# A change to a kernel

A Trainium2 kernel in raw Bass. Each change is traced through the code before it is run; then its result is given, and at the end why.

## The inputs

From the reference program:

~~~python
kernel_name = 'mk_conv_preact_d1_conv_nchw256_r2_d849b3'
_drawn_inputs = setup_inputs
def setup_inputs(seed: int=0):
    np.random.seed(seed)
    _w = jnp.asarray
    def _rec_inputs():
        import jax
        import jax.numpy as jnp
        _gk = jax.random.key(seed)
        x = -0.0002091 + 1 * jax.random.normal(jax.random.fold_in(_gk, 1), (32, 128, 56, 56), jnp.float32)
        return x
    x = _rec_inputs()
    def _L0_conv_setup():
        import jax, jax.numpy as jnp
        import numpy as np
        THRESHOLD = 0.05
        def _quantize(weight, Wp, Wn):
            max_val = jnp.max(jnp.abs(weight))
            safe_max = jnp.where(max_val > 0, max_val, jnp.ones_like(max_val))
            w_norm = jnp.where(max_val > 0, weight / safe_max, weight)
            delta = THRESHOLD * jnp.max(jnp.abs(w_norm))
            tern = jnp.where(w_norm > delta, 1.0, jnp.where(w_norm < -delta, -1.0, 0.0)).astype(weight.dtype)
            wq = jnp.where(tern > 0, Wp[0] * tern, jnp.where(tern < 0, Wn[0] * tern, tern))
            return wq
        key = jax.random.key(seed)
        k1, k2, k3 = jax.random.split(key, 3)
        x = jax.random.normal(k1, (32, 128, 56, 56), dtype=jnp.float32)
        weight = jax.random.normal(k2, (128, 128, 3, 3), dtype=jnp.float32) * 0.05
        bias = jax.random.normal(k3, (128,), dtype=jnp.float32) * 0.01
        Wp = jnp.ones((1,), dtype=jnp.float32)
        Wn = jnp.ones((1,), dtype=jnp.float32)
        return {'x': x, 'weight': weight, 'bias': bias, 'Wp': Wp, 'Wn': Wn}
    _L0_conv_all = _L0_conv_setup()
    _L0_conv_in = {k: v for k, v in _L0_conv_all.items() if k in ('weight', 'bias', 'Wp', 'Wn')}
    del _L0_conv_all
    return {'x': x, 'L0_conv_weight': _L0_conv_in['weight'], 'L0_conv_bias': _L0_conv_in['bias'], 'L0_conv_Wp': _L0_conv_in['Wp'], 'L0_conv_Wn': _L0_conv_in['Wn']}
def setup_inputs(seed=0):
    import zlib
    import numpy as np
    out = dict(_drawn_inputs(seed))
    spreads = {}
    factors = {'L0_conv_bias': 174.019}
    for name, (base, spread) in spreads.items():
        noise = np.random.default_rng([zlib.crc32(name.encode()), seed]).standard_normal(out[name].shape)
        drawn = base * np.exp(spread * noise) if base else spread * noise
        out[name] = jnp.asarray(drawn.astype(out[name].dtype))
    for name, factor in factors.items():
        out[name] = (out[name] * factor).astype(out[name].dtype)
    return out
~~~

## The kernel

This version passes the check below. Parts that the changes do not touch are left out, as marked.

~~~python
from contextlib import ExitStack
import concourse.bass as bass
from concourse import mybir
P = 128
GROUPS = 32
EPS = 1e-5
THRESHOLD = 0.05
NORM_SCALE = 256.0
VAR_SCALE = (NORM_SCALE / 2) ** -2
X_BUFS = 4
HALVES = 2
C, D, A, B = range(4)
EVEN, ODD = range(2)
BANKS = 4
VAR_COL, MEAN_COL = 510, 511
HI, LO = range(2)
PSUM_BANK = 512
WARM_UP = 6
TURNS = (0.5, -0.5, -1.0)
ALU = mybir.AluOpType
ACT = mybir.ActivationFunctionType
F16 = mybir.dt.float16
F32 = mybir.dt.float32
I32 = mybir.dt.int32
AX_X = mybir.AxisListType.X
def conv_preact_kernel(nc, x, weight, bias, wp, wn, out):
    N_IMG, CH, H, W = x.shape
    TAPS = 3
    PAIRS = W // 2
    ROWS = H // HALVES
    COLS = ROWS * PAIRS
    BANK_ROWS = H // BANKS
    BANK_COLS = BANK_ROWS * PAIRS
    FIRST_ROWS = ROWS + 1
    GROUP_N = CH // GROUPS * H * W
# ... lines 36 to 40 left out
    with ExitStack() as ctx:
        def sb(name, shape, dt=F32):
            return ctx.enter_context(nc.sbuf_tensor(name, shape, dt))
        def sem(name):
            return ctx.enter_context(nc.semaphore(name))
        x_sb = [sb(f"x{b}", [P, H, W]) for b in range(X_BUFS)]
        plane = [sb(f"plane{j}", [P, H, PAIRS]) for j in range(4)]
        other_c = sb("other_c", [P, H, PAIRS])
        parts = sb("parts", [P, 2, 4, 2, H, PAIRS], F16)
        c_sb = sb("c_sb", [P, BANKS, BANK_ROWS, PAIRS])
# ... lines 51 to 59 left out
        group_mean = sb("group_mean", [P, P])
# ... lines 61 to 70 left out
        eps_sb = sb("eps_sb", [P, 1])
        neg_eps_sb = sb("neg_eps_sb", [P, 1])
        root_of_zero = sb("root_of_zero", [P, 1])
        out_scale = sb("out_scale", [P, 2, 2])
        sums = sb("sums", [P, X_BUFS, 2])
        first_sum = sb("first_sum", [P, 1])
        negmean = sb("negmean", [P, X_BUFS])
        neg2mean = sb("neg2mean", [P, X_BUFS])
        neg_var = sb("neg_var", [P, X_BUFS])
        std = sb("std", [P, X_BUFS])
        rstd0 = sb("rstd0", [P, X_BUFS])
        newton = sb("newton", [P, X_BUFS])
        norm_scale = sb("norm_scale", [P, X_BUFS])
        even_ps = ctx.enter_context(nc.psum_tensor("even_rows", [P, BANKS * PSUM_BANK], F32))
        odd_ps = ctx.enter_context(nc.psum_tensor("odd_rows", [P, BANKS * PSUM_BANK], F32))
        STATS_BANK = (BANKS - 1) * PSUM_BANK
        var_ps = odd_ps[:, STATS_BANK + VAR_COL:STATS_BANK + VAR_COL + 1]
        stats_ps = odd_ps[:, STATS_BANK + VAR_COL:STATS_BANK + MEAN_COL + 1]
        mean_ps = odd_ps[:, STATS_BANK + MEAN_COL:STATS_BANK + MEAN_COL + 1]
        def product_ps(odd, b0=0, b1=BANKS):
            banks = (odd_ps if odd else even_ps)[:].rearrange("p (b c) -> p b c", c=PSUM_BANK)
            return banks[:, b0:b1, 0:BANK_COLS].rearrange("p b (r w) -> p b r w", w=PAIRS)
# ... lines 93 to 113 left out
        sum_ready = sem("sum_ready")
        mean_summed = sem("mean_summed")
        negmean_ready = sem("negmean_ready")
        sumsq_ready = sem("sumsq_ready")
        var_summed = sem("var_summed")
        var_ready = sem("var_ready")
        std_ready = sem("std_ready")
        rstd_ready = sem("rstd_ready")
        newton_ready = sem("newton_ready")
        scale_of_x_ready = sem("scale_of_x_ready")
        edges_ready = sem("edges_ready")
        plane_ready = [sem(f"plane_ready{j}") for j in range(4)]
        hi_ready = [sem(f"hi_ready{j}") for j in range(4)]
        lo_ready = [sem(f"lo_ready{j}") for j in range(4)]
        product_done = [sem(f"product_done{j}") for j in range(4)]
        c_ready = sem("c_ready")
        d_ready = sem("d_ready")
        even_done = sem("even_done")
# ... lines 132 to 138 left out
        def wait(eng, s, value):
            if not (isinstance(value, int) and value <= 0):
                eng.wait_ge(s, value)
# ... lines 142 to 147 left out
            def count(self, per=1, plus=0):
                return self.q * (per * X_BUFS) + (self.j * per + plus)
            def half(self, h, per=1, plus=0):
                return self.count(HALVES * per, h * per + plus)
        def slots(p, eng, emit, ahead=3):
# ... lines 153 to 166 left out
        def plane_of(img, j):
            return other_c if j == C and img.pair else plane[j]
        def sum_of(img):
            k = (img.buf - 1) % X_BUFS
            return sums[:, k, 1:2]
        def b_slice(img):
            return slice(img.buf, img.buf + 1)
        def part(img, j, which):
            return parts[:, img.pair, j, which]
        def first_rows(t, h):
            return t[:, h * FIRST_ROWS:FIRST_ROWS + h * (H - FIRST_ROWS), :]
# ... lines 178 to 255 left out
        def _(pool):
# ... lines 257 to 272 left out
            def run(p):
                def difference_b(img, h):
                    rows = slice(h * ROWS, (h + 1) * ROWS)
                    even = columns(x_sb[img.buf], EVEN)
                    ins = nc.gpsimd.tensor_tensor(plane[B][:, rows, 0:PAIRS - 1], even[:, rows, 0:PAIRS - 1],
                                                  even[:, rows, 1:], ALU.subtract)
                    if h:
                        ins.then_inc(plane_ready[B], 1)
                def first_half_b(img, now):
                    pool.wait_ge(x_loaded[img.buf], img.turn * 32 + 32)
                    wait(pool, lo_ready[B], img.count())
                    if now:
                        wait(pool, product_done[A], now.half(1, 1, 1))
                        if now.j:
                            pool.wait_ge(lo_ready[C], img.count(plus=1))
                    else:
                        pool.wait_ge(var_ready, img.count(plus=1))
                    difference_b(img, 0)
                def second_half_b(img, prev):
                    if prev:
                        wait(pool, product_done[B], prev.half(1, 1, 1))
                        pool.wait_ge(lo_ready[D], img.count(plus=1))
                    else:
                        pool.wait_ge(plane_ready[A], img.count(plus=1))
                    difference_b(img, 1)
                def add_residual(img, h):
                    written = img.count(plus=1)
                    if not isinstance(written, int):
                        written = pool.to_reg(written)
                    pool.wait_ge(consts_ready, 2 + len(TURNS))
                    pool.wait_ge(even_done, written)
                    pool.wait_ge(odd_done, written)
                    y = y_sb[img.buf][:, ROWS * h:ROWS * (h + 1), :].rearrange("p h w -> p (h w)")
                    of = (out_dram if p else x_dram)[img.count(plus=-p * N_IMG)][:, h * 2 * COLS:(h + 1) * 2 * COLS]
                    pool.dma_start(y, of, accum_op=ALU.add).then_inc(residual_added[img.buf][h], 16)
                def emit(prev, now, nxt, far):
                    if now:
                        second_half_b(now, prev)
                    if prev and now:
                        add_residual(prev, 0)
                        if nxt or p:
                            add_residual(prev, 1)
                    if nxt:
                        first_half_b(nxt, now)
                slots(p, pool, emit)
            run(0)
            pool.wait_ge(flag_ready, 1)
            with pool.If(pool.value_load(differ[0:1, 0:1], min_val=0, max_val=1) != 0):
                run(1)
        @block.scalar
        def _(act):
# ... lines 324 to 329 left out
            def run(p):
                def copy_c(img):
                    if p == 0:
                        act.wait_ge(scale_ready, 1)
                        act.wait_ge(bias_loaded, 16)
                    act.wait_ge(product_done[C], img.half(HALVES - 1, 1, 1))
                    wait(act, odd_done, img.count())
                    nc.scalar.activation(c_sb[:], product_ps(EVEN), ACT.Identity, bias=(no_bias if p else bias_sb)[:, 0:1],
                                         scale=out_scale[:, p, 0:1]).then_inc(c_ready, 1)
                def copy_d(img):
                    act.wait_ge(product_done[D], img.half(HALVES - 1, 1, 1))
                    wait(act, even_done, img.count())
                    nc.scalar.activation(d_sb[:], product_ps(ODD), ACT.Identity, bias=(no_bias if p else bias_sb)[:, 0:1],
                                         scale=out_scale[:, p, 1:2]).then_inc(d_ready, 1)
                def make_hi(img, j):
                    act.wait_ge(scale_of_x_ready, img.count(plus=1))
                    act.wait_ge(plane_ready[j], img.count(plus=1))
                    if j in (A, B):
                        act.wait_ge(edges_ready, img.count(plus=1))
                    wait(act, product_done[j], img.count(HALVES, -HALVES))
                    nc.scalar.activation(part(img, j, HI), plane_of(img, j)[:], ACT.Copy,
                                         scale=norm_scale[:, b_slice(img)]).then_inc(hi_ready[j], 1)
                def centre(img):
                    act.wait_ge(sum_ready, img.count(plus=1))
                    act.wait_ge(negmean_ready, img.count(plus=1))
                    c = plane_of(img, C)
                    nc.scalar.activation(c[:], c[:], ACT.Identity,
                                         bias=neg2mean[:, b_slice(img)]).then_inc(plane_ready[C], 1)
                def make_first_hi(img):
                    act.wait_ge(scale_of_x_ready, img.count(plus=1))
                    act.wait_ge(plane_ready[C], img.count(plus=1))
                    wait(act, product_done[C], img.count(HALVES, -HALVES))
                    for h, ready in ((0, half_hi_ready), (1, hi_ready[C])):
                        nc.scalar.activation(first_rows(part(img, C, HI), h), first_rows(plane_of(img, C), h), ACT.Copy,
                                             scale=norm_scale[:, b_slice(img)]).then_inc(ready, 1)
                def take_mean(img):
                    if img.j in (0, 2, 3):
                        act.wait_ge(mean_summed, 3 * p + max(img.j, 1))
                    else:
                        act.wait_ge(var_summed, img.count())
                    b = b_slice(img)
                    nc.scalar.activation(neg2mean[:, b], mean_ps, ACT.Copy, scale=2.0)
                    nc.scalar.activation(negmean[:, b], mean_ps, ACT.Copy).then_inc(negmean_ready, 1)
                def edges(img):
                    act.wait_ge(negmean_ready, img.count(plus=1))
                    for j in (A, B):
                        wait(act, lo_ready[j], img.count())
                    xs, bias = x_sb[img.buf], negmean[:, b_slice(img)]
                    nc.scalar.activation(plane[A][:, :, 0], xs[:, :, 1], ACT.Identity, bias=bias)
                    nc.scalar.activation(plane[B][:, :, PAIRS - 1], xs[:, :, W - 2], ACT.Identity,
                                         bias=bias).then_inc(edges_ready, 1)
                def sum_squares(img):
                    act.wait_ge(negmean_ready, img.count(plus=1))
                    nc.scalar.activation(junk[:], x_sb[img.buf][:].rearrange("p h w -> p (h w)"), ACT.Square,
                                         bias=negmean[:, b_slice(img)],
                                         accum_out=sums[:, img.buf, 0:1]).then_inc(sumsq_ready, 1)
                def root(img):
                    act.wait_ge(var_summed, img.count(plus=1))
                    variance(img)
                    nc.scalar.activation(std[:, b_slice(img)], var_ps, ACT.Sqrt, bias=eps_sb[:],
                                         scale=-VAR_SCALE).then_inc(std_ready, 1)
                def variance(img):
                    nc.scalar.activation(neg_var[:, b_slice(img)], var_ps, ACT.Identity, bias=neg_eps_sb[:],
                                         scale=VAR_SCALE).then_inc(var_ready, 1)
                def emit(prev, now, nxt, far):
                    first_slot, second_slot = not now and not prev, now and not prev
                    third_slot = prev and prev.j == 0
                    if first_slot:
                        take_mean(nxt)
                        sum_squares(nxt)
# ... lines 400 to 413 left out
                        make_hi(nxt, C)
                        make_hi(nxt, D)
                        edges(nxt)
                    elif third_slot:
                        take_mean(nxt)
                        sum_squares(nxt)
                        copy_c(now)
                        make_hi(now, A)
                        root(nxt)
                        make_hi(now, B)
                        copy_d(now)
                        centre(nxt)
                        make_hi(nxt, C)
                        take_mean(far)
                        centre(far)
                        make_hi(nxt, D)
                        edges(nxt)
                        make_hi(nxt, A)
                        sum_squares(far)
                    elif now:
                        make_hi(now, B)
                        if nxt and prev.j != 1:
                            centre(nxt)
                        if nxt:
                            root(nxt)
                        if far:
                            take_mean(far)
                        copy_c(now)
                        copy_d(now)
                        if nxt:
                            make_hi(nxt, C)
                            make_hi(nxt, D)
                            edges(nxt)
                            make_hi(nxt, A)
                        if far:
                            sum_squares(far)
                slots(p, act, emit)
            run(0)
            act.wait_ge(flag_ready, 1)
            with act.If(act.value_load(differ[0:1, 0:1], min_val=0, max_val=1) != 0):
                for h in range(HALVES):
                    act.wait_ge(y_stored[1][h], N_IMG // X_BUFS * 16)
                act.dma_start(w_raw, weight.rearrange("o i h w -> o (i h w)")).then_inc(w_loaded, 16)
                run(1)
        @block.vector
        def _(dve):
# ... lines 460 to 493 left out
            def run(p):
# ... lines 495 to 502 left out
                def make_c(img):
                    dve.wait_ge(x_loaded[img.buf], img.turn * 32 + 32)
                    wait(dve, lo_ready[C], img.count(plus=-1))
                    xs = x_sb[img.buf]
                    nc.vector.scalar_tensor_tensor(plane_of(img, C)[:], columns(xs, EVEN), 1.0, columns(xs, ODD), ALU.mult, ALU.add,
                                                   accum_out=sum_of(img)).then_inc(sum_ready, 1)
# ... lines 509 to 529 left out
                def make_d(img):
                    plane_free(img, D)
                    xs = x_sb[img.buf]
                    nc.vector.tensor_tensor(plane[D][:], columns(xs, ODD), columns(xs, EVEN),
                                            ALU.subtract).then_inc(plane_ready[D], 1)
                def make_a(img):
                    plane_free(img, A)
                    odd = columns(x_sb[img.buf], ODD)
                    nc.vector.tensor_tensor(plane[A][:, :, 1:], odd[:, :, 1:], odd[:, :, 0:PAIRS - 1],
                                            ALU.subtract).then_inc(plane_ready[A], 1)
                def first_rstd(img):
                    b = b_slice(img)
                    dve.wait_ge(std_ready, img.count(plus=1))
                    nc.vector.reciprocal(rstd0[:, b], std[:, b]).then_inc(rstd_ready, 1)
                def newton_factor(img):
                    b = b_slice(img)
                    dve.wait_ge(rstd_ready, img.count(plus=1))
                    nc.vector.tensor_scalar(newton[:, b], rstd0[:, b], rstd0[:, b], neg_var[:, b],
                                            ALU.mult, ALU.mult).then_inc(newton_ready, 1)
                def scale_of_x(img):
                    b = b_slice(img)
                    dve.wait_ge(newton_ready, img.count(plus=1))
                    nc.vector.tensor_scalar(norm_scale[:, b], newton[:, b], 3.0, rstd0[:, b],
                                            ALU.add, ALU.mult).then_inc(scale_of_x_ready, 1)
                def rstd_of_x(img):
                    first_rstd(img)
                    newton_factor(img)
                    scale_of_x(img)
                def make_lo(img, j):
                    dve.wait_ge(hi_ready[j], img.count(plus=1))
                    nc.vector.scalar_tensor_tensor(part(img, j, LO), plane_of(img, j)[:], norm_scale[:, b_slice(img)],
                                                   part(img, j, HI), ALU.mult, ALU.subtract).then_inc(lo_ready[j], 1)
                def make_first_lo(img):
                    for h, hi, lo in ((0, half_hi_ready, half_lo_ready), (1, hi_ready[C], lo_ready[C])):
                        dve.wait_ge(hi, p + 1 if h == 0 else img.count(plus=1))
                        nc.vector.scalar_tensor_tensor(first_rows(part(img, C, LO), h), first_rows(plane_of(img, C), h),
                                                       norm_scale[:, b_slice(img)], first_rows(part(img, C, HI), h),
                                                       ALU.mult, ALU.subtract).then_inc(lo, 1)
                def output_rows(img, odd):
                    prod, other, ready, done = ((A, d_sb, d_ready, even_done), (B, c_sb, c_ready, odd_done))[odd]
                    dve.wait_ge(product_done[prod], img.half(HALVES - 1, 1, 1))
                    dve.wait_ge(ready, img.count(plus=1))
                    for h in range(HALVES):
                        wait(dve, y_stored[img.buf][h], img.turn * 16)
                    nc.vector.scalar_tensor_tensor(columns_of(y_sb[img.buf], 0, BANKS, odd), product_ps(odd),
                                                   out_scale[:, p, 0:1], other[:], ALU.mult, ALU.add).then_inc(done, 1)
# ... lines 576 to 588 left out
                def last_output_rows(img, b0, b1, odd, done):
                    prod, other = ((A, d_sb), (B, c_sb))[odd]
                    if b1 % 2:
                        dve.wait_ge(last_bank_done[odd], p + 1)
                    else:
                        dve.wait_ge(product_done[prod], img.half(b1 // 2 - 1, 1, 1))
                    dve.wait_ge(last_residual, 4 * p + 2 * (b0 // 2) + odd + 1)
                    wait(dve, y_stored[img.buf][b0 // 2], img.turn * 16)
                    nc.vector.scalar_tensor_tensor(columns_of(y_sb[img.buf], b0, b1, odd), product_ps(odd, b0, b1), out_scale[:, p, 0:1], other[:, b0:b1],
                                                   ALU.mult, ALU.add).then_inc(done, 1)
                def emit(prev, now, nxt, far):
                    first_slot, second_slot = not now and not prev, now and not prev
                    third_slot = prev and prev.j == 0
                    if first_slot:
                        if p == 0:
                            local_max()
# ... lines 605 to 625 left out
                        make_lo(nxt, C)
                        make_c(far)
                        make_lo(nxt, D)
                    elif now and nxt:
                        output_rows(prev, ODD)
                        if third_slot:
                            make_a(now)
                        if far:
                            make_c(far)
                        make_lo(now, A)
                        first_rstd(nxt)
                        make_d(nxt)
                        newton_factor(nxt)
                        make_lo(now, B)
                        scale_of_x(nxt)
                        make_a(nxt)
                        make_lo(nxt, C)
                        output_rows(now, EVEN)
                        make_lo(nxt, D)
                    elif now:
                        output_rows(prev, ODD)
                        make_lo(now, A)
                        make_lo(now, B)
                        if p == 0:
                            add_half_residual(prev)
                        for odd in (EVEN, ODD):
# ... lines 652 to 657 left out
                        last_output_rows(now, 2, 3, ODD, last_rows_done[ODD])
                        last_output_rows(now, 3, 4, EVEN, even_done)
                        last_output_rows(now, 3, 4, ODD, odd_done)
                slots(p, dve, emit)
            run(0)
            with dve.If(dve.value_load(differ[0:1, 0:1], min_val=0, max_val=1) != 0):
                negative_weights()
                run(1)
        @block.tensor
        def _(pe):
            def run(p):
# ... lines 669 to 671 left out
                def turn_weights(of):
                    pe.wait_ge(w_ternary, p + 1)
                    taps = {C: ((0, 0), (1, 0), (2, 0)), D: ((0, 1), (1, 0), (2, 1)), A: ((0, 2),), B: ((2, 2),)}
                    for j in of:
# ... lines 676 to 680 left out
                        ins.then_inc(w_turned, 1)
                def warm_up():
                    for _ in range(WARM_UP):
                        nc.tensor.matmul(odd_ps[:, 0:TAPS * P], turn[:, 0],
                                         turn[:].rearrange("p k c -> p (k c)"), start=True, stop=True)
                def sum_first_mean(img):
                    pe.wait_ge(sum_ready, img.count(plus=1))
                    nc.tensor.matmul(mean_ps, group_mean[:], first_sum[:], start=True, stop=False)
                    nc.tensor.matmul(mean_ps, group_mean[:], sum_of(img), start=False,
                                     stop=True).then_inc(mean_summed, 1)
                def sum_mean(img, start):
                    pe.wait_ge(sum_ready, img.count(plus=1))
                    nc.tensor.matmul(mean_ps, group_mean[:], sum_of(img), start=start, stop=True,
                                     skip_group_check=not start).then_inc(mean_summed, 1)
                def sum_stats(img, ahead):
                    pe.wait_ge(sumsq_ready, img.count(plus=1))
                    if ahead:
                        pe.wait_ge(sum_ready, ahead.count(plus=1))
                        nc.tensor.matmul(stats_ps, group_mean[:], sums[:, img.buf, :], start=True,
                                         stop=True).then_inc(var_summed, 1)
                    else:
                        nc.tensor.matmul(var_ps, group_mean[:], sums[:, img.buf, 0:1], start=True,
                                         stop=True).then_inc(var_summed, 1)
                def sum_var(img, start):
                    pe.wait_ge(sumsq_ready, img.count(plus=1))
                    nc.tensor.matmul(var_ps, group_mean[:], sums[:, img.buf, 0:1], start=start, stop=True,
                                     skip_group_check=not start).then_inc(var_summed, 1)
                def multiply(img, prod, b, done=None):
                    odd = prod in (D, B)
                    for kh, which in ((1, HI), (0, HI), (0, LO), (2, HI), (2, LO), (1, LO)):
# ... lines 711 to 719 left out
                        ins.then_inc(done, 1)
                def emit(prev, now, nxt, far):
                    first_slot, second_slot = not now and not prev, now and not prev
                    third_slot = prev and prev.j == 0
                    if first_slot:
                        wait(pe, odd_done, nxt.count())
                        wait(pe, even_done, nxt.count())
                        if p == 0:
                            turn_max()
                        sum_first_mean(nxt)
                        pe.wait_ge(negmean_ready, nxt.count(plus=1))
                        turn_weights((C, D))
                        sum_stats(nxt, far)
                        pe.wait_ge(std_ready, nxt.count(plus=1))
                        pe.wait_ge(negmean_ready, far.count(plus=1))
                        turn_weights((A, B))
                        warm_up()
                    if second_slot:
                        pe.wait_ge(w_ready, 4 * p + 2)
                    if now:
                        if second_slot:
                            pe.wait_ge(half_lo_ready, p + 1)
                        else:
                            pe.wait_ge(lo_ready[C], now.count(plus=1))
                        wait(pe, even_done, now.count())
                        multiply(now, C, 0)
                        multiply(now, C, 1)
                        if second_slot:
                            pe.wait_ge(lo_ready[C], now.count(plus=1))
                        multiply(now, C, 2)
                        multiply(now, C, 3)
                        wait(pe, odd_done, now.count())
                        if third_slot:
                            sum_mean(nxt, start=True)
                        pe.wait_ge(lo_ready[D], now.count(plus=1))
                        multiply(now, D, 0)
                        if nxt and not second_slot and not third_slot:
                            sum_stats(nxt, far)
                        multiply(now, D, 1)
                        if second_slot:
                            pe.wait_ge(w_ready, 4 * p + 4)
                        multiply(now, D, 2)
                        if second_slot:
                            sum_var(nxt, start=True)
                        if third_slot:
                            pe.wait_ge(negmean_ready, nxt.count(plus=1))
                            sum_var(nxt, start=False)
                        if nxt:
                            pe.wait_ge(std_ready, nxt.count(plus=1))
                        if far and not second_slot and not third_slot:
                            pe.wait_ge(negmean_ready, far.count(plus=1))
                        multiply(now, D, 3)
                        pe.wait_ge(lo_ready[A], now.count(plus=1))
                        pe.wait_ge(c_ready, now.count(plus=1))
                        multiply(now, A, 0)
                        multiply(now, A, 1)
                        if nxt:
                            multiply(now, A, 2)
                            multiply(now, A, 3)
                        pe.wait_ge(lo_ready[B], now.count(plus=1))
                        pe.wait_ge(d_ready, now.count(plus=1))
                        if third_slot:
                            sum_mean(far, start=False)
                        multiply(now, B, 0)
                        multiply(now, B, 1)
                        if not nxt:
                            multiply(now, A, 2, done=last_bank_done[EVEN])
                        multiply(now, B, 2, done=None if nxt else last_bank_done[ODD])
                        if not nxt:
                            multiply(now, A, 3)
                        if third_slot:
                            pe.wait_ge(negmean_ready, far.count(plus=1))
                        multiply(now, B, 3)
                slots(p, pe, emit)
            pe.wait_ge(consts_ready, 2 + len(TURNS))
# ... lines 795 to 798 left out
_INS = ['x', 'L0_conv_weight', 'L0_conv_bias', 'L0_conv_Wp', 'L0_conv_Wn']
def kernel(**inputs):
# ... lines 801 to 806 left out
    for name in _INS:
        a = _np.ascontiguousarray(inputs[name])
        arrays[f"in_{name}_dram"] = a
        args.append(nc.dram_tensor(f"in_{name}_dram", a.shape, _mybir.dt.from_np(a.dtype), kind="ExternalInput").ap())
    shape = inputs['x'].shape
    args.append(nc.dram_tensor("out_0_dram", shape, _mybir.dt.float32, kind="ExternalOutput").ap())
# ... lines 813 to 816 left out
~~~

## The check

Each version is built for the chip and then run in the instruction-level simulator with its race detector on. The run must end, and the outputs must be finite and agree with the reference within bounds. A version can fail by a data race, a semaphore race, a deadlock, NaN or inf, wrong values, a read of memory that it has not written, or a refusal by the build. The simulator fills memory that was never written with NaN and refuses most reads of bytes that still belong to an earlier tile.

## Change 1, to the kernel above

~~~diff
--- before.py
+++ after.py
@@ -84,9 +84,14 @@
         even_ps = ctx.enter_context(nc.psum_tensor("even_rows", [P, BANKS * PSUM_BANK], F32))
         odd_ps = ctx.enter_context(nc.psum_tensor("odd_rows", [P, BANKS * PSUM_BANK], F32))
         STATS_BANK = (BANKS - 1) * PSUM_BANK
-        var_ps = odd_ps[:, STATS_BANK + VAR_COL:STATS_BANK + VAR_COL + 1]
-        stats_ps = odd_ps[:, STATS_BANK + VAR_COL:STATS_BANK + MEAN_COL + 1]
-        mean_ps = odd_ps[:, STATS_BANK + MEAN_COL:STATS_BANK + MEAN_COL + 1]
+        def stats_ps(odd, c0, c1):
+            return (odd_ps if odd else even_ps)[:, STATS_BANK + c0:STATS_BANK + c1]
+        def var_ps(img):
+            return stats_ps(0 < img.j <= X_BUFS, VAR_COL, VAR_COL + 1)
+        def mean_ps(img):
+            return stats_ps(2 < img.j <= X_BUFS + 1, MEAN_COL, MEAN_COL + 1)
+        def both_ps(img):
+            return stats_ps(0 < img.j <= X_BUFS, VAR_COL, MEAN_COL + 1)
         def product_ps(odd, b0=0, b1=BANKS):
             banks = (odd_ps if odd else even_ps)[:].rearrange("p (b c) -> p b c", c=PSUM_BANK)
             return banks[:, b0:b1, 0:BANK_COLS].rearrange("p b (r w) -> p b r w", w=PAIRS)
@@ -278,15 +283,19 @@
                                                   even[:, rows, 1:], ALU.subtract)
                     if h:
                         ins.then_inc(plane_ready[B], 1)
-                def first_half_b(img, now):
+                def first_half_b(img, now, third):
                     pool.wait_ge(x_loaded[img.buf], img.turn * 32 + 32)
                     wait(pool, lo_ready[B], img.count())
                     if now:
                         wait(pool, product_done[A], now.half(1, 1, 1))
-                        if now.j:
+                        if now.j >= X_BUFS - 1 and third:
+                            pool.wait_ge(sum_ready, third.count(plus=1))
+                        elif now.j >= X_BUFS:
                             pool.wait_ge(lo_ready[C], img.count(plus=1))
+                        elif now.j:
+                            pool.wait_ge(plane_ready[A], img.count(plus=1))
                     else:
-                        pool.wait_ge(var_ready, img.count(plus=1))
+                        pool.wait_ge(std_ready, img.count(plus=1))
                     difference_b(img, 0)
                 def second_half_b(img, prev):
                     if prev:
@@ -305,7 +314,7 @@
                     y = y_sb[img.buf][:, ROWS * h:ROWS * (h + 1), :].rearrange("p h w -> p (h w)")
                     of = (out_dram if p else x_dram)[img.count(plus=-p * N_IMG)][:, h * 2 * COLS:(h + 1) * 2 * COLS]
                     pool.dma_start(y, of, accum_op=ALU.add).then_inc(residual_added[img.buf][h], 16)
-                def emit(prev, now, nxt, far):
+                def emit(prev, now, nxt, far, third):
                     if now:
                         second_half_b(now, prev)
                     if prev and now:
@@ -313,8 +322,8 @@
                         if nxt or p:
                             add_residual(prev, 1)
                     if nxt:
-                        first_half_b(nxt, now)
-                slots(p, pool, emit)
+                        first_half_b(nxt, now, third)
+                slots(p, pool, emit, ahead=4)
             run(0)
             pool.wait_ge(flag_ready, 1)
             with pool.If(pool.value_load(differ[0:1, 0:1], min_val=0, max_val=1) != 0):
@@ -363,13 +372,13 @@
                         nc.scalar.activation(first_rows(part(img, C, HI), h), first_rows(plane_of(img, C), h), ACT.Copy,
                                              scale=norm_scale[:, b_slice(img)]).then_inc(ready, 1)
                 def take_mean(img):
-                    if img.j in (0, 2, 3):
-                        act.wait_ge(mean_summed, 3 * p + max(img.j, 1))
+                    if img.j in (0, 2):
+                        act.wait_ge(mean_summed, 2 * p + 1 + img.j // 2)
                     else:
                         act.wait_ge(var_summed, img.count())
                     b = b_slice(img)
-                    nc.scalar.activation(neg2mean[:, b], mean_ps, ACT.Copy, scale=2.0)
-                    nc.scalar.activation(negmean[:, b], mean_ps, ACT.Copy).then_inc(negmean_ready, 1)
+                    nc.scalar.activation(neg2mean[:, b], mean_ps(img), ACT.Copy, scale=2.0)
+                    nc.scalar.activation(negmean[:, b], mean_ps(img), ACT.Copy).then_inc(negmean_ready, 1)
                 def edges(img):
                     act.wait_ge(negmean_ready, img.count(plus=1))
                     for j in (A, B):
@@ -385,15 +394,13 @@
                                          accum_out=sums[:, img.buf, 0:1]).then_inc(sumsq_ready, 1)
                 def root(img):
                     act.wait_ge(var_summed, img.count(plus=1))
-                    variance(img)
-                    nc.scalar.activation(std[:, b_slice(img)], var_ps, ACT.Sqrt, bias=eps_sb[:],
+                    b = b_slice(img)
+                    nc.scalar.activation(neg_var[:, b], var_ps(img), ACT.Identity, bias=neg_eps_sb[:],
+                                         scale=VAR_SCALE).then_inc(var_ready, 1)
+                    nc.scalar.activation(std[:, b], var_ps(img), ACT.Sqrt, bias=eps_sb[:],
                                          scale=-VAR_SCALE).then_inc(std_ready, 1)
-                def variance(img):
-                    nc.scalar.activation(neg_var[:, b_slice(img)], var_ps, ACT.Identity, bias=neg_eps_sb[:],
-                                         scale=VAR_SCALE).then_inc(var_ready, 1)
                 def emit(prev, now, nxt, far):
                     first_slot, second_slot = not now and not prev, now and not prev
-                    third_slot = prev and prev.j == 0
                     if first_slot:
                         take_mean(nxt)
                         sum_squares(nxt)
@@ -414,39 +421,41 @@
                         make_hi(nxt, C)
                         make_hi(nxt, D)
                         edges(nxt)
-                    elif third_slot:
-                        take_mean(nxt)
-                        sum_squares(nxt)
+                    elif now and now.j < X_BUFS:
+                        if now.j == 1:
+                            take_mean(nxt)
+                            sum_squares(nxt)
+                            make_hi(now, A)
+                        make_hi(now, B)
+                        if now.j == 1:
+                            centre(nxt)
                         copy_c(now)
-                        make_hi(now, A)
                         root(nxt)
-                        make_hi(now, B)
+                        take_mean(far)
                         copy_d(now)
-                        centre(nxt)
                         make_hi(nxt, C)
-                        take_mean(far)
-                        centre(far)
                         make_hi(nxt, D)
                         edges(nxt)
                         make_hi(nxt, A)
                         sum_squares(far)
+                        centre(far)
                     elif now:
-                        make_hi(now, B)
-                        if nxt and prev.j != 1:
-                            centre(nxt)
                         if nxt:
                             root(nxt)
                         if far:
                             take_mean(far)
+                            sum_squares(far)
+                        make_hi(now, B)
                         copy_c(now)
+                        if nxt:
+                            make_hi(nxt, C)
                         copy_d(now)
                         if nxt:
-                            make_hi(nxt, C)
                             make_hi(nxt, D)
                             edges(nxt)
                             make_hi(nxt, A)
                         if far:
-                            sum_squares(far)
+                            centre(far)
                 slots(p, act, emit)
             run(0)
             act.wait_ge(flag_ready, 1)
@@ -544,13 +553,14 @@
                 def newton_factor(img):
                     b = b_slice(img)
                     dve.wait_ge(rstd_ready, img.count(plus=1))
-                    nc.vector.tensor_scalar(newton[:, b], rstd0[:, b], rstd0[:, b], neg_var[:, b],
-                                            ALU.mult, ALU.mult).then_inc(newton_ready, 1)
+                    dve.wait_ge(var_ready, img.count(plus=1))
+                    nc.vector.scalar_tensor_tensor(newton[:, b], neg_var[:, b], rstd0[:, b], rstd0[:, b],
+                                                   ALU.mult, ALU.mult).then_inc(newton_ready, 1)
                 def scale_of_x(img):
                     b = b_slice(img)
                     dve.wait_ge(newton_ready, img.count(plus=1))
-                    nc.vector.tensor_scalar(norm_scale[:, b], newton[:, b], 3.0, rstd0[:, b],
-                                            ALU.add, ALU.mult).then_inc(scale_of_x_ready, 1)
+                    nc.vector.scalar_tensor_tensor(norm_scale[:, b], newton[:, b], 3.0, rstd0[:, b],
+                                                   ALU.add, ALU.mult).then_inc(scale_of_x_ready, 1)
                 def rstd_of_x(img):
                     first_rstd(img)
                     newton_factor(img)
@@ -558,7 +568,8 @@
                 def make_lo(img, j):
                     dve.wait_ge(hi_ready[j], img.count(plus=1))
                     nc.vector.scalar_tensor_tensor(part(img, j, LO), plane_of(img, j)[:], norm_scale[:, b_slice(img)],
-                                                   part(img, j, HI), ALU.mult, ALU.subtract).then_inc(lo_ready[j], 1)
+                                                   part(img, j, HI), ALU.mult,
+                                                   ALU.subtract).then_inc(lo_ready[j], 1)
                 def make_first_lo(img):
                     for h, hi, lo in ((0, half_hi_ready, half_lo_ready), (1, hi_ready[C], lo_ready[C])):
                         dve.wait_ge(hi, p + 1 if h == 0 else img.count(plus=1))
@@ -596,9 +607,8 @@
                     wait(dve, y_stored[img.buf][b0 // 2], img.turn * 16)
                     nc.vector.scalar_tensor_tensor(columns_of(y_sb[img.buf], b0, b1, odd), product_ps(odd, b0, b1), out_scale[:, p, 0:1], other[:, b0:b1],
                                                    ALU.mult, ALU.add).then_inc(done, 1)
-                def emit(prev, now, nxt, far):
+                def emit(prev, now, nxt, far, third):
                     first_slot, second_slot = not now and not prev, now and not prev
-                    third_slot = prev and prev.j == 0
                     if first_slot:
                         if p == 0:
                             local_max()
@@ -626,20 +636,35 @@
                         make_lo(nxt, C)
                         make_c(far)
                         make_lo(nxt, D)
-                    elif now and nxt:
+                    elif now and now.j < X_BUFS:
                         output_rows(prev, ODD)
-                        if third_slot:
+                        if now.j == 1:
                             make_a(now)
-                        if far:
-                            make_c(far)
+                        make_c(far)
                         make_lo(now, A)
+                        make_lo(now, B)
                         first_rstd(nxt)
                         make_d(nxt)
                         newton_factor(nxt)
+                        make_a(nxt)
+                        scale_of_x(nxt)
+                        output_rows(now, EVEN)
+                        make_lo(nxt, C)
+                        if now.j == X_BUFS - 1:
+                            make_c(third)
+                        make_lo(nxt, D)
+                    elif now and nxt:
+                        output_rows(prev, ODD)
+                        first_rstd(nxt)
+                        make_lo(now, A)
+                        newton_factor(nxt)
+                        make_d(nxt)
+                        scale_of_x(nxt)
                         make_lo(now, B)
-                        scale_of_x(nxt)
                         make_a(nxt)
                         make_lo(nxt, C)
+                        if third:
+                            make_c(third)
                         output_rows(now, EVEN)
                         make_lo(nxt, D)
                     elif now:
@@ -658,7 +683,7 @@
                         last_output_rows(now, 2, 3, ODD, last_rows_done[ODD])
                         last_output_rows(now, 3, 4, EVEN, even_done)
                         last_output_rows(now, 3, 4, ODD, odd_done)
-                slots(p, dve, emit)
+                slots(p, dve, emit, ahead=4)
             run(0)
             with dve.If(dve.value_load(differ[0:1, 0:1], min_val=0, max_val=1) != 0):
                 negative_weights()
@@ -685,26 +710,21 @@
                                          turn[:].rearrange("p k c -> p (k c)"), start=True, stop=True)
                 def sum_first_mean(img):
                     pe.wait_ge(sum_ready, img.count(plus=1))
-                    nc.tensor.matmul(mean_ps, group_mean[:], first_sum[:], start=True, stop=False)
-                    nc.tensor.matmul(mean_ps, group_mean[:], sum_of(img), start=False,
+                    nc.tensor.matmul(mean_ps(img), group_mean[:], first_sum[:], start=True, stop=False)
+                    nc.tensor.matmul(mean_ps(img), group_mean[:], sum_of(img), start=False,
                                      stop=True).then_inc(mean_summed, 1)
-                def sum_mean(img, start):
+                def sum_mean(img):
                     pe.wait_ge(sum_ready, img.count(plus=1))
-                    nc.tensor.matmul(mean_ps, group_mean[:], sum_of(img), start=start, stop=True,
-                                     skip_group_check=not start).then_inc(mean_summed, 1)
+                    nc.tensor.matmul(mean_ps(img), group_mean[:], sum_of(img), start=True, stop=True).then_inc(mean_summed, 1)
                 def sum_stats(img, ahead):
                     pe.wait_ge(sumsq_ready, img.count(plus=1))
                     if ahead:
                         pe.wait_ge(sum_ready, ahead.count(plus=1))
-                        nc.tensor.matmul(stats_ps, group_mean[:], sums[:, img.buf, :], start=True,
+                        nc.tensor.matmul(both_ps(img), group_mean[:], sums[:, img.buf, :], start=True,
                                          stop=True).then_inc(var_summed, 1)
                     else:
-                        nc.tensor.matmul(var_ps, group_mean[:], sums[:, img.buf, 0:1], start=True,
+                        nc.tensor.matmul(var_ps(img), group_mean[:], sums[:, img.buf, 0:1], start=True,
                                          stop=True).then_inc(var_summed, 1)
-                def sum_var(img, start):
-                    pe.wait_ge(sumsq_ready, img.count(plus=1))
-                    nc.tensor.matmul(var_ps, group_mean[:], sums[:, img.buf, 0:1], start=start, stop=True,
-                                     skip_group_check=not start).then_inc(var_summed, 1)
                 def multiply(img, prod, b, done=None):
                     odd = prod in (D, B)
                     for kh, which in ((1, HI), (0, HI), (0, LO), (2, HI), (2, LO), (1, LO)):
@@ -720,7 +740,7 @@
                         ins.then_inc(done, 1)
                 def emit(prev, now, nxt, far):
                     first_slot, second_slot = not now and not prev, now and not prev
-                    third_slot = prev and prev.j == 0
+                    late_stats = now and now.j < X_BUFS
                     if first_slot:
                         wait(pe, odd_done, nxt.count())
                         wait(pe, even_done, nxt.count())
@@ -730,44 +750,49 @@
                         pe.wait_ge(negmean_ready, nxt.count(plus=1))
                         turn_weights((C, D))
                         sum_stats(nxt, far)
+                        turn_weights((A, B))
+                        warm_up()
                         pe.wait_ge(std_ready, nxt.count(plus=1))
                         pe.wait_ge(negmean_ready, far.count(plus=1))
-                        turn_weights((A, B))
-                        warm_up()
                     if second_slot:
                         pe.wait_ge(w_ready, 4 * p + 2)
                     if now:
+                        wait(pe, even_done, now.count())
+                        if nxt and not late_stats:
+                            sum_stats(nxt, far)
+                        if now.j == 1:
+                            sum_mean(nxt)
                         if second_slot:
                             pe.wait_ge(half_lo_ready, p + 1)
                         else:
                             pe.wait_ge(lo_ready[C], now.count(plus=1))
-                        wait(pe, even_done, now.count())
                         multiply(now, C, 0)
                         multiply(now, C, 1)
                         if second_slot:
                             pe.wait_ge(lo_ready[C], now.count(plus=1))
                         multiply(now, C, 2)
+                        if nxt and not late_stats:
+                            pe.wait_ge(std_ready, nxt.count(plus=1))
+                        if far and not late_stats:
+                            pe.wait_ge(negmean_ready, far.count(plus=1))
+                        if now.j == 1:
+                            pe.wait_ge(negmean_ready, nxt.count(plus=1))
                         multiply(now, C, 3)
                         wait(pe, odd_done, now.count())
-                        if third_slot:
-                            sum_mean(nxt, start=True)
                         pe.wait_ge(lo_ready[D], now.count(plus=1))
                         multiply(now, D, 0)
-                        if nxt and not second_slot and not third_slot:
-                            sum_stats(nxt, far)
                         multiply(now, D, 1)
                         if second_slot:
                             pe.wait_ge(w_ready, 4 * p + 4)
+                        if late_stats and now.j:
+                            sum_stats(nxt, far)
                         multiply(now, D, 2)
                         if second_slot:
-                            sum_var(nxt, start=True)
-                        if third_slot:
-                            pe.wait_ge(negmean_ready, nxt.count(plus=1))
-                            sum_var(nxt, start=False)
-                        if nxt:
+                            sum_stats(nxt, None)
+                        if late_stats:
                             pe.wait_ge(std_ready, nxt.count(plus=1))
-                        if far and not second_slot and not third_slot:
-                            pe.wait_ge(negmean_ready, far.count(plus=1))
+                            if now.j:
+                                pe.wait_ge(negmean_ready, far.count(plus=1))
                         multiply(now, D, 3)
                         pe.wait_ge(lo_ready[A], now.count(plus=1))
                         pe.wait_ge(c_ready, now.count(plus=1))
@@ -778,8 +803,6 @@
                             multiply(now, A, 3)
                         pe.wait_ge(lo_ready[B], now.count(plus=1))
                         pe.wait_ge(d_ready, now.count(plus=1))
-                        if third_slot:
-                            sum_mean(far, start=False)
                         multiply(now, B, 0)
                         multiply(now, B, 1)
                         if not nxt:
@@ -787,8 +810,6 @@
                         multiply(now, B, 2, done=None if nxt else last_bank_done[ODD])
                         if not nxt:
                             multiply(now, A, 3)
-                        if third_slot:
-                            pe.wait_ge(negmean_ready, far.count(plus=1))
                         multiply(now, B, 3)
                 slots(p, pe, emit)
             pe.wait_ge(consts_ready, 2 + len(TURNS))
~~~

### Trace

**1. Inventory, in diff order.**
- PSUM: `var_ps`, `mean_ps`, `both_ps` become functions of the image. They use column 510/511 of bank 3 in `odd_ps` or `even_ps`.
- Pool: `first_half_b` takes `third` and waits on `sum_ready`, `lo_ready[C]`, `plane_ready[A]` or `std_ready`.
- ACT: `take_mean` thresholds change, `variance` is folded into `root`, and `emit` is reordered (`centre(far)` closes the slot).
- DVE: `newton_factor` and `scale_of_x` become `scalar_tensor_tensor`, a `var_ready` wait is added, and `make_c(third)` appears with `ahead=4`.
- PE: `sum_var` goes, `sum_mean` runs once, `sum_stats` moves, and the waits in the first slot move behind `warm_up`.

**2. Does each statistic get read where it was written?**
- Image 0: `both_ps(0)` is even, writing var 0 and mean 1. `mean_ps(0)`, `mean_ps(1)` and `var_ps(0)` are even.
- `now.j=0`: `sum_stats(nxt, None)` writes var 1 odd, and `var_ps(1)` is odd.
- `now.j=1`: `sum_mean(2)` is even and `mean_ps(2)` is even. `sum_stats(2,3)` writes odd; `var_ps(2)` and `mean_ps(3)` are odd.
- `now.j=2,3`: vars 3, 4 and means 4, 5 are odd, within `<= X_BUFS` and `<= X_BUFS + 1`.
- `now.j=4`: var 5 and mean 6 are both even, and so are later ones.

Every pair matches. Column use is 14*28 = 392 product columns, so 510 and 511 are clear.

**3. Semaphore values.** `mean_summed` now rises twice per run: `2p+1` for j=0 and `2p+2` for j=2, matching `2 * p + 1 + img.j // 2`. Image 1 waits `var_summed >= 1`, which is `sum_stats(0,1)`. Image 3 waits for 3, the increment of `sum_stats(2,3)`. Image 6 waits for 6, that of `sum_stats(5,6)`. All agree for p=0, and `count` is the same helper for p=1.

**4. Bank conflict in even bank 3, middle slot n >= 4?** PE does `wait(pe, even_done, now.count())`, so DVE has read the even rows of n-1. The ACT copy of n-1 finished before product A through `c_ready`. `sum_stats` then writes columns 510..511. PE continues with C banks 0..2, and waits `std_ready(nxt)` and `negmean_ready(far)` before `multiply(now, C, 3)`. ACT's three kinds of read of that bank are over by then. The Trainium skill's PSUM page says `first_mm` clears bits for the whole bank; the previous group there is complete, and C's own group starts afterwards. At the tail, absent `far` drops both the mean write and its wait.

**5. Odd bank 3, `now.j` 1 to 3.** `odd_done` is waited before D. `sum_stats` comes after D bank 1, D bank 2 touches another bank, and `std_ready` plus `negmean_ready(far)` precede `multiply(now, D, 3)`. Slot 0 has `sum_stats(nxt, None)` after D bank 2 and `std_ready` before D bank 3. For slot 1, mean 2 lies in even bank 3, closed by the `negmean_ready` wait before C bank 3.

**6. First slot: do the moved waits expose something?** `turn_weights((A, B))` and `warm_up` now precede `std_ready(0)` and `negmean_ready(1)`. Their reads are in even bank 3. `warm_up` writes `odd_ps[:, 0:TAPS * P]`, odd bank 0. The location in `turned_ps` is left out. D banks 0 and 1 are issued before `w_ready, 4 * p + 4`, and all C banks before it too. That fits A and B being turned in odd banks 2 and 3, away from the even statistics. Whether turned C or D lies in even bank 3 or odd bank 0 cannot be settled; this stays a residual risk.

**7. Deadlock, slot 1.** PE needs `sum_ready(2)`, whose `make_c` belongs to DVE's slot 0, then mean 2. ACT takes it, does `sum_squares(2)`, `make_hi(1,A)` and `make_hi(1,B)`. These need DVE `make_a(1)` and pool `second_half_b(1)`, itself needing `product_done[B]` of 0 and `lo_ready[D]` of 1; all are earlier. `root(2)` needs `sum_stats(2,3)`, hence `make_c(3)`, which DVE issues before `make_lo(1,A)`. `take_mean(3)` comes before `copy_d(1)`, and PE waits for it before D bank 3: no cycle. DVE's `output_rows(1, EVEN)` needs `copy_d`, which precedes `make_hi(2,C)` on ACT.

**8. Deadlock, slots 3 and n.** Slot 4's `sum_stats(5,6)` needs `sum_squares(5)` (ACT slot 3) and `make_c(6)` (DVE slot 3, `now.j == X_BUFS - 1`). At slot n, `make_c(n+3)` follows `make_lo(n+1,C)` and waits for exactly that count. `make_hi(n+1,C)` needs `centre(n+1)`, last in ACT slot n-1, and `scale_of_x(n+1)`, earlier on DVE. ACT reaches it after `copy_c(n)`, whose inputs C and `odd_done(n-1)` are ready. Pool waits `sum_ready(n+3)` only after `lo_ready[B]` and product A of n, none of which depend on pool's next work. The x load of n+3 reuses the buffer of n-1, whose last printed pool read is `second_half_b(n-1)`, one slot earlier. The load order, `x_free` and `slots` are left out.

**9. Plane reuse and double work.** `make_c` runs for 2 (slot 0), 3, 4, 5 as `far`, then 6 and on as `third`: once each. `centre`: 2 as `nxt` in slot 1, 3 at its end, then one per slot. `sum_squares` gives 2 and 3 in slot 1, then 4, 5, 6. Image n+3 overwrites the C plane of n+1 after its lo, which itself waited on hi. `sums[:, buf, 1]` is rewritten four images later, after `negmean_ready` closed its read.

**10. New DVE operands.** `(neg_var * rstd0) * rstd0` and `(newton + 3.0) * rstd0` equal the former expressions. All inputs are `[P,1]` fp32 in SBUF starting at partition 0, so the quadrant warning of the Trainium skill's VectorE page does not apply. It also warns that same-engine read-after-write needs a wait: `rstd_ready` and `newton_ready` supply it, and `var_ready` orders ACT's `neg_var`.

**11. Pool waits removed.** `var_ready` becomes `std_ready` for image 0, a later event on the same ACT queue. For j 1 and 2, `plane_ready[A]` of `nxt` comes from DVE without pool's help. The B plane itself is guarded by `lo_ready[B]`, unchanged.

**12. Weighing.** No printed line gives a fault. The riskiest new access is the `sum_stats` write and ACT read in even bank 3, closed by `even_done` before it and `std_ready`/`negmean_ready` before C bank 3. The left-out turned-weight banks and loop bounds carry what risk remains. The forecast is a pass.

Verdict before the run: it passes the check (chance of passing: 77 in 100).

### Result

The version passed the check.

## Why change 1 passed

A near version deadlocked:

~~~text
DeadlockException: Deadlock detected!
simulate(): machine quiescent with 12 timeline(s) still parked — deadlock:
  Core 0: DVE waits for an instruction of its own.
  The program has branches, so an instruction said to be still to come may never run.
  Core 0: DVE is stuck at I-2406 (TensorScalarPtr, kernel.py:517): lo_ready0 (Sem157) is 5 and must be >= 6. DVE I-2408 (TensorScalarPtr, kernel.py:572) would add 1, but comes 1 instruction after this wait, on the same engine; 18 more instructions would add to it.
[cut]
~~~

From that version to this one (the hunks that bear on the fault; 10 others are left out):

~~~diff
--- before.py
+++ after.py
@@ -664,17 +657,19 @@
                         output_rows(prev, ODD)
                         first_rstd(nxt)
+                        make_lo(now, A)
+                        newton_factor(nxt)
                         make_d(nxt)
-                        newton_factor(nxt)
-                        make_lo_ab(now)
                         scale_of_x(nxt)
+                        make_lo(now, B)
                         make_a(nxt)
+                        make_lo(nxt, C)
                         if third:
                             make_c(third)
-                        make_lo(nxt, C)
                         output_rows(now, EVEN)
                         make_lo(nxt, D)
                     elif now:
                         output_rows(prev, ODD)
-                        make_lo_ab(now)
+                        make_lo(now, A)
+                        make_lo(now, B)
                         if p == 0:
                             add_half_residual(prev)
~~~

The easiest place to break was the new order on the vector queue. Before its instruction, `make_c(img)` does `wait(dve, lo_ready[C], img.count(plus=-1))`. For `third`, three images after `now`, that count is now.j + 3 - 1 = now.j + 2. Only `make_lo(nxt, C)` brings `lo_ready[C]` there, because image now.j + 1 gives the increment numbered now.j + 2. Both instructions sit on one in-order queue, so `make_lo(nxt, C)` must come first. The passing version issues it before `if third: make_c(third)`, and in the earlier slots before `if now.j == X_BUFS - 1: make_c(third)`.

The near version had the two swapped in the `now and nxt` branch. The first slot to use that branch is now.j = 4, where `third` is image 7, so the wait is for 6 while images 0 to 4 have given 5. The message says the same: `lo_ready0` is 5 and must be >= 6, and I-2408 "would add 1, but comes 1 instruction after this wait, on the same engine". The deciding rule comes from the code and the message: a wait cannot be met by a later instruction of its own queue.

On a chip. No chip run of this version is shown, and a pass in the simulator leaves that open.

The trace in hindsight. The forecast was right. Step 8 decided it: "`make_c(n+3)` follows `make_lo(n+1,C)` and waits for exactly that count". At n = 4 both numbers are 6, the very pair on which the near version stopped. Step 11 is false in "comes from DVE without pool's help": `make_a(nxt)` follows `make_lo(now, B)`, which needs `make_hi(now, B)` and so `plane_ready[B]` from the pool's `second_half_b(now)`. That work is earlier on the pool queue, so no cycle forms. The recounted semaphore values, banks and 14*28 = 392 hold. Step 6 rested on the left-out `turned_ps` and partly on a guess about turned banks; steps 8 and 9 leaned on left-out `slots`, load order and the earliest slots. The pass settles those doubts for the simulator only.

To carry over. When a producer for a later image is moved forward on an in-order queue, compute its wait value at the first slot of each branch, and, where the increment reaching that value comes from the same queue, check that it is issued earlier there.
